# A change to a kernel

A Trainium2 kernel in raw Bass. Each change is traced through the code before it is run; then its result is given, and at the end why.

## The inputs

From the reference program:

~~~python
kernel_name = 'mk_adaln_d1_jaxref_r8_2b9be3'
~~~

The reference program's inputs, by name, type and shape:

~~~text
L0_attn_x: float32 [8, 512, 128]
L0_attn_Wq: float32 [128, 128]
L0_attn_bq: float32 [128]
L0_attn_Wk: float32 [128, 128]
L0_attn_bk: float32 [128]
L0_attn_Wv: float32 [128, 128]
L0_attn_bv: float32 [128]
L0_attn_Wp: float32 [128, 128]
L0_attn_bp: float32 [128]
L0_ffn_shared_gate: float32 [256, 128]
L0_ffn_shared_up: float32 [256, 128]
L0_ffn_shared_down: float32 [128, 256]
L0_ffn_gate_w: float32 [8, 128, 256]
L0_ffn_up_w: float32 [8, 128, 256]
L0_ffn_down_w: float32 [8, 256, 128]
L0_ffn_router_w: float32 [8, 128]
L0_ffn_routing_bias: float32 [8]
L0_c: float32 [8, 128]
L0_wmod: float32 [128, 768]
~~~

## The kernel

This version passes the check below. Parts that the changes do not touch are left out, as marked.

~~~python
from contextlib import ExitStack
import concourse.bass as bass
from concourse import mybir
ALU = mybir.AluOpType
ACT = mybir.ActivationFunctionType
AX_X = mybir.AxisListType.X
F32 = mybir.dt.float32
BF16 = mybir.dt.bfloat16
P = 128
B, T, C = 8, 512, 128
H = 16
DH = C // H
TT = T // P
HG = 4
G = H // HG
SLOTS = G * TT
# ... lines 17 to 19 left out
E, I = 8, 256
IC = I // P
PARTS = 3
PROD = PARTS * PARTS * DH
MROW = PROD
M_PARTS = 2
STACK = PROD + M_PARTS
ONES0 = 64
SCALE = float(DH) ** -0.5
EPS = 1e-5
U32 = mybir.dt.uint32
I32 = mybir.dt.int32
TOKENS = B * T
# ... lines 33 to 38 stand in the diff
FAR = 1 << 20
def adaln_block(nc: bass.Bass, x, Wq, bq, Wk, bk, Wv, bv, Wp, bp, sh_gate, sh_up, sh_down,
                gate_w, up_w, down_w, router_w, routing_bias, c, wmod, out):
    ctx = ExitStack()
    with ctx:
        def sb(name, shape, dt=F32):
            return ctx.enter_context(nc.sbuf_tensor(name, shape, dt))
        def psum(name, shape):
            return ctx.enter_context(nc.psum_tensor(name, shape, F32))
        def sem(name):
            return ctx.enter_context(nc.semaphore(name))
        st_bank = [psum(f"st{i}", [P, T]) for i in range(2)]
        mx_bank = [psum(f"mx{i}", [P, 2, T]) for i in range(2)]
        pv_bank = psum("pv", [P, T])
        misc = psum("misc", [P, T])
        misc_bf = misc[:, :].bitcast(BF16)
        qs = [sb(f"qs{i}", [P, H, T], BF16) for i in range(2)]
        ks = [sb(f"ks{i}", [P, H, T], BF16) for i in range(2)]
# ... lines 57 to 61 left out
        w_sgn = scratch[0][:, 0:4 * C].rearrange("p (i c) -> p i c", c=C)
        w_neg = scratch[0][:, 4 * C:8 * C].rearrange("p (i c) -> p i c", c=C)
        nat = scratch[0][:, 8 * C:14 * C].rearrange("p (j c) -> p j c", c=C)
        ident = sb("ident", [P, P])
        ident_bf = sb("ident_bf", [P, P], BF16)
        w_nat = sb("w_nat", [P, 4, C])
        alpha = sb("alpha", [P, 4])
        wT = sb("wT", [P, 4, C])
        bias_qkv = sb("bias_qkv", [P, 3])
# ... lines 71 to 79 left out
        hT = sb("hT", [P, T])
        qk_f = [sb(f"qk_f{i}", [P, T]) for i in range(2)]
        qk_r = sb("qk_r", [P, T])
        qk_parts = [sb(f"qk_parts{i}", [P, PARTS, T], BF16) for i in range(2)]
        neg_max = [sb(f"neg_max{i}", [P, HG, TT]) for i in range(2)]
        m_rows = [sb(f"m_rows{i}", [HG * TT, M_PARTS, P], BF16) for i in range(2)]
# ... lines 86 to 121 left out
        mv1 = sb("mv1", [P, TT, 2])
        rstd1 = sb("rstd1", [P, TT])
# ... lines 124 to 126 left out
        ve1 = sb("ve1", [P, TT])
        ve2 = sb("ve2", [P, TT])
        minus_half = sb("minus_half", [P, TT])
        ln2 = sb("ln2", [P, TT, C])
        rec = [sb(f"rec{i}", [P, K_TOP, TT, REC]) for i in range(2)]
        x1 = sb("x1", [P, B * TT, C])
# ... lines 133 to 144 left out
        digit = sb("digit", [P, RING])
        digits = sb("digits", [P, UNITS // RING, RING])
# ... lines 147 to 152 stand in the diff
        odd_q, odd_k = (b[1][:].rearrange("p h t -> p (h t)").bitcast(F32) for b in (qs, ks))
        xu = [odd_k[:, i * REC:(i + 1) * REC] for i in range(RING)]
# ... lines 155 to 163 left out
        results = [[(odd_q, odd_k)[b // (B // 2)][:, (2 * (b % (B // 2)) + k) * T:(2 * (b % (B // 2)) + k + 1) * T]
                    .rearrange("p (t c) -> p t c", t=TT) for k in range(K_TOP)] for b in range(B)]
        q_dram = [nc.dram_tensor(f"q_parts{i}", (PARTS, DH, H, T), BF16).ap() for i in range(2)]
        routed_dram = nc.dram_tensor("routed", (E * REGION + P, REC), F32).ap()
        result_dram = nc.dram_tensor("results", (K_TOP * TOKENS, C), F32).ap()
# ... lines 169 to 175 stand in the diff
        consts_ready = sem("consts_ready")
        setup_dve = sem("setup_dve")
# ... lines 178 to 180 left out
        stats1_ready = sem("stats1_ready")
        rstd1_ready = sem("rstd1_ready")
        ln1_ready = sem("ln1_ready")
        first_ready = sem("first_ready")
        rest_ready = sem("rest_ready")
        parts_ready = sem("parts_ready")
        q_stored = sem("q_stored")
        k_stored = sem("k_stored")
        key_ones = [sem(f"key_ones{i}") for i in range(2)]
        v_ready = [sem(f"v_ready{i}") for i in range(2)]
        var1_ready = sem("var1_ready")
# ... lines 192 to 206 left out
        stack_loaded = [[sem(f"stack_loaded{i}_{g}") for g in range(G)] for i in range(2)]
        misc_full = sem("misc_full")
        misc_free = sem("misc_free")
        mx_full = sem("mx_full")
        mx_free = sem("mx_free")
        m_row_loaded = [sem(f"m_row_loaded{i}") for i in range(2)]
# ... lines 213 to 254 left out
        gb_loaded = sem("gb_loaded")
        gate_chain = sem("gate_chain")
# ... lines 257 to 263 stand in the diff
        OF_BEFORE = ("y1", "yT", "out", "h2T", "lg", "rank")
        OF_AFTER = ("v", "ln1", "q", "k", "m0")
        FIRST = [u for n, slot in enumerate(AT_SLOT) for u in slot + ["rows"] * (n == 3) if u not in OF_BEFORE]
# ... lines 267 to 276 left out
            def plus(self, k):
                return Batch(self.const + k, self.it)
        def use(b, what):
            if b.const == -1:
                return BEFORE.index(what)
            if b.const == 0:
                return len(BEFORE) + FIRST.index(what)
            steady = len(BEFORE) + len(FIRST) + min(b.n - 1, B - 3) * len(STEADY)
            if b.const < B - 2:
                return steady + STEADY.index(what)
# ... lines 287 to 293 stand in the diff
        CHOOSE_STEPS = 2 + 2 * TT + 3 + 1
        AHEAD, B0, B1, B_LAST = Batch(-1), Batch(0), Batch(1), Batch(B - 1)
        def batches(body):
            body(B0, True, False)
# ... lines 298 to 302 left out
        def score_bank(b, n, hh):
            if wide(b, n) and hh >= 2:
                return mx_bank[1][:, hh % 2, :]
            return st_bank[hh % 2][:]
        def sum_bank(b):
            return mx_bank[b // 2 % 2][:, 1, :]
# ... lines 309 to 314 stand in the diff
                return [f], [f + 1, f + 2]
            f = 2 * (SLOTS * b.n + n + SLOTS // 2)
# ... lines 317 to 319 left out
        def all_stored(b, i):
            return (16 * PARTS, 16)[i] * (b.n + 2)
        def first_part(dve, b, i, done):
            if b.const > 0:
                dve.wait_ge((q_stored, k_stored)[i], all_stored(b.plus(-1), i))
            dve.wait_ge(misc_free, done + 1)
            dve.tensor_copy(qk_parts[i][:, 0, :], qk_f[i][:]).then_inc(first_ready, 1)
        def split_qk(eng, b, i):
            parts, f = qk_parts[i], qk_f[i]
            eng.wait_ge(first_ready, 2 * b.n + i + 1)
            if b.const > 0 or i > 0:
                eng.wait_ge(parts_ready, 2 * b.n + i)
            eng.tensor_tensor(qk_r[:], f[:], parts[:, 0, :], ALU.subtract).then_inc(rest_ready, 1)
            hold(eng, rest_ready, 4 * b.n + 2 * i + 1)
            eng.tensor_copy(parts[:, 1, :], qk_r[:]).then_inc(rest_ready, 1)
            eng.wait_ge(rest_ready, 4 * b.n + 2 * i + 2)
            eng.tensor_tensor(parts[:, 2, :], qk_r[:], parts[:, 1, :], ALU.subtract).then_inc(parts_ready, 1)
# ... lines 337 to 339 left out
        def fill_keys(eng, i):
            eng.memset(ks[i][ONES0:ONES0 + 32].rearrange("p h t -> p (h t)").bitcast(F32), two_ones).then_inc(key_ones[i], 1)
        def fill_values(eng, i):
            eng.memset(vs[i][:], 0.0).then_inc(v_cleared[i], 1)
            eng.wait_ge(v_cleared[i], 1)
            eng.memset(value_rows(i, 0)[:, :, :, DH], 1.0).then_inc(v_ready[i], 1)
            eng.memset(value_rows(i, 1)[:, :, :, DH], 1.0).then_inc(v_ready[i], 1)
        def hold(eng, sem_, value):
            eng.wait_ge(sem_, value)
            eng.sem_inc(held[eng.engine], 1)
# ... lines 350 to 352 left out
        def move_results(eng, half):
            for slot in range(RING):
                eng.wait_ge(yu_sent[slot], 16 * UNITS // RING)
            for b in range(B):
                eng.dma_start(results[b][half], result_v[:, half, b]).then_inc(results_loaded[b], 16)
            for place, b in enumerate(OUT_ORDER):
                if place % 2 != half:
                    continue
                eng.wait_ge(out_ready, place + 1)
                eng.dma_start(out_v[:, b], x1[:, TT * b:TT * (b + 1), :]).then_inc(out_stored, 16)
        block = ctx.enter_context(nc.Block())
        @block.sync
# ... lines 365 to 371 stand in the diff
            sp.dma_start(router_bias[:], routing_bias.partition_broadcast(P)).then_inc(small_loaded, 16)
            sp.dma_start(nat[:, 0:2, :], sh_gate.rearrange("(j p) c -> p j c", p=P)).then_inc(shared_loaded, 16)
            sp.dma_start(nat[:, 2:4, :], sh_up.rearrange("(j p) c -> p j c", p=P)).then_inc(shared_loaded, 16)
            sp.dma_start(nat[:, 4:6, :], sh_down.rearrange("c (j i) -> c j i", j=IC)).then_inc(shared_loaded, 16)
            def load_x(b):
                sp.wait_ge(ln1_ready, TT * b.n)
                sp.dma_start(x_in[:], x[bass.ds(b.n, 1)].rearrange("o (p t) c -> p (o t) c", p=P)).then_inc(x_in_loaded, 16)
            def store_parts(b, i):
# ... lines 380 to 382 left out
                sp.wait_ge(parts_ready, 2 * b.n + i + 1)
                if i == 0:
                    for j in range(PARTS):
                        sp.dma_start(q_dram[b.par][j].rearrange("d h t -> h d t"), qk_parts[0][:, j, :]).then_inc(q_stored, 16)
                else:
                    sp.dma_start(k_dram[b.par].rearrange("h d i t -> (h d) i t"), qk_parts[1][:]).then_inc(k_stored, 16)
# ... lines 389 to 392 left out
            def load_q_stack(b, g):
                if b.const >= 2:
                    hold(sp, pv_done, SLOTS * (b.n - 1))
                elif g == 0:
                    sp.wait_ge(key_ones[b.par], 1)
                if b.const > 0 or g > 0:
                    sp.wait_ge(q_stored, all_stored(b, 0))
                for i in range(PARTS):
# ... lines 401 to 414 stand in the diff
                sp.dma_start(gb_dram, mod_rows[:, 3, :]).then_inc(mod_stored, 16)
            def load_modulation(b):
# ... lines 417 to 424 left out
            def spread_max(b, g, done):
                sp.wait_ge(misc_free, done + 1)
                for k in range(M_PARTS):
                    sp.dma_start(qs[b.par][MROW + k:MROW + k + 1, HG * g:HG * (g + 1), :].rearrange("p h (t q) -> p (h t) q", t=TT),
                                 m_rows[g % 2][:, k, :]).then_inc(m_row_loaded[g % 2], 16)
# ... lines 430 to 433 left out
            load_x(B1)
            sp.wait_ge(parts_ready, 1)
# ... lines 436 to 446 stand in the diff
                spread_max(b, 1, use(b, "m1"))
                if not last:
                    load_stack(b.plus(1), 0)
                load_x_again(b)
                spread_max(b, 2, use(b, "m2"))
                if not last:
                    load_stack(b.plus(1), 1)
# ... lines 454 to 501 left out
            sp.wait_ge(q_stored, all_stored(B_LAST, 0))
            sp.wait_ge(k_stored, all_stored(B_LAST, 1))
        @block.gpsimd
        def _(pool):
            pool.memset(ident[:], 0.0).then_inc(setup_pool, 1)
            pool.wait_ge(setup_pool, 1)
            pool.affine_select(out=ident[:], in_=ident[:], compare_op=ALU.not_equal, fill=1.0, base=0,
                               pattern=[[-1, P]], channel_multiplier=1).then_inc(consts_ready, 1)
# ... lines 510 to 517 stand in the diff
            pool.sem_inc(rows_free, 2)
            pool.iota(expert_no[:], pattern=[[1, E]], base=0, channel_multiplier=0,
                      allow_small_or_imprecise_dtypes=True).then_inc(consts_ready, 1)
            pool.iota(next_row[0][:], pattern=[[REGION, E]], base=0, channel_multiplier=0,
# ... lines 522 to 527 left out
            pool.iota(first_row[:], pattern=[[REGION, E]], base=0, channel_multiplier=0,
                      allow_small_or_imprecise_dtypes=True).then_inc(consts_ready, 1)
            pool.iota(unit_start[:], pattern=[[P, UNITS]], base=0, channel_multiplier=0,
                      allow_small_or_imprecise_dtypes=True).then_inc(consts_ready, 1)
            pool.affine_select(out=earlier[:], in_=ones_bf[:, 0:E * E].rearrange("p (e f) -> p e f", e=E), compare_op=ALU.is_gt,
# ... lines 533 to 544 stand in the diff
                pool.tensor_tensor(bp_ga[:], bp_bc[:], ga, ALU.mult).then_inc(bp_ga_ready, 1)
                pool.tensor_tensor(wp_ga[:], wT[:, 3, :], ga, ALU.mult).then_inc(wp_ga_ready, 1)
                pool.wait_ge(bp_ga_ready, b.n + 1)
                pool.wait_ge(x_ep_loaded, 16 * (b.n + 1))
                pool.tensor_tensor(x_ep[:], x_ep[:], bp_ga[:].unsqueeze(1).to_broadcast([P, TT, C]),
                                   ALU.add).then_inc(xres_ready, 1)
            def modulate2(b):
                pool.wait_ge(ln2_ready, TT * (b.n + 1))
                pool.tensor_tensor(ln2[:], ln2[:], mod_now[b.par][:, 2:3, :].to_broadcast([P, TT, C]),
                                   ALU.mult).then_inc(h2_chain, 1)
                pool.wait_ge(h2_chain, b.n + 1)
                pool.wait_ge(rows_free, b.n + 1)
                for k in range(K_TOP):
                    pool.tensor_tensor(rec[b.par][:, k, :, 0:C], ln2[:],
                                       mod_now[b.par][:, 1:2, :].to_broadcast([P, TT, C]), ALU.add).then_inc(h2_ready, 1)
                pool.tensor_copy(rec[b.par][:, :, :, C + 1], home[:]).then_inc(home_ready, 1)
                hold(pool, home_ready, 2 * b.n + 1)
                pool.tensor_scalar(home[:], home[:], float(T), None, ALU.add).then_inc(home_ready, 1)
            def scatter(b):
                hold(pool, rows_ready, b.n + 1)
                for k in range(K_TOP):
                    for t in range(TT):
                        pool.indirect_dma_start(out=routed_dram, out_offset=bass.IndirectOffsetOnAxis(ap=row_u[:, k, t:t + 1], axis=0),
                                                in_=rec[b.par][:, k, t, :], in_offset=None).then_inc(scattered, 16)
# ... lines 569 to 580 stand in the diff
                if b.const < B - 2:
                    rstd(mv1, ve1, var1_ready, rstd1, rstd1_ready, stats1_ready, b.plus(2))
                if not first:
                    rstd(mv2, ve2, var2_ready, rstd2, rstd2_ready, stats2_ready, b.plus(-1))
# ... lines 585 to 605 left out
        def _(act):
# ... lines 607 to 609 left out
            act.wait_ge(misc_full, use(AHEAD, "c") + 1)
            act.activation(silu_T[:], misc[:, 0:B], ACT.Silu)
            act.activation(router_T[:], misc[:, B:B + E], ACT.Copy).then_inc(misc_free, 1)
            act.wait_ge(misc_full, use(AHEAD, "mod") + 1)
# ... lines 614 to 622 stand in the diff
                act.activation(hT[:], misc[:], ACT.Identity, bias=mod_T[:, 0, bass.ds(nb, 1)],
                               scale=mod_T[:, 1, bass.ds(nb, 1)]).then_inc(misc_free, 1)
            def evacuate_qk(b, i, done):
                act.wait_ge(misc_full, done + 1)
                if b.const > 0:
                    act.wait_ge(parts_ready, 2 * (b.n - 1) + i + 1)
                act.activation(qk_f[i][:], misc[:], ACT.Identity, bias=bias_qkv[:, i:i + 1]).then_inc(misc_free, 1)
            def evacuate_v(b, done):
                act.wait_ge(misc_full, done + 1)
                v = misc[:].rearrange("p (t r s d) -> p t r s d", r=2, s=HG, d=DH)
                act.activation(value_rows(b.par, 0)[:, :, :, 0:DH], v[:, :, 0], ACT.Copy)
                act.activation(value_rows(b.par, 1)[:, :, :, 0:DH], v[:, :, 1], ACT.Copy).then_inc(misc_free, 1)
            def exponentials(b, n):
# ... lines 636 to 638 left out
                for hh in range(HG):
                    act.wait_ge(st_full, HG * quad + hh + 1)
                    act.activation(pt[n % 2][:, hh, :], score_bank(b, n, hh), ACT.Exp, scale=SCALE).then_inc(exp_done, 1)
            def evacuate_y(b, g):
                act.wait_ge(pv_done, SLOTS * b.n + Y_SLOTS * (g + 1))
                act.activation(y_strips[:], pv_bank[:], ACT.Copy).then_inc(y_evacuated, 1)
            def evacuate_yT(done):
                act.wait_ge(misc_full, done + 1)
                act.activation(yT[:], misc[:], ACT.Identity, bias=bias_qkv[:, 2:3]).then_inc(misc_free, 1)
            def evacuate_h2T(b, done):
                act.wait_ge(misc_full, done + 1)
                act.activation(h2T_now[:], misc[:], ACT.Copy)
                act.activation(h2T[:, bass.ds(T * b.n, T)], misc[:], ACT.Copy).then_inc(misc_free, 1)
# ... lines 652 to 678 stand in the diff
                    if n == 0 and not first:
                        act.wait_ge(misc_full, use(b.plus(-1), "y0") + 1)
# ... lines 681 to 685 left out
                    if n == 3 and first:
                        act.wait_ge(misc_full, use(b, "rows") + 1)
                        act.activation(mod_rows.rearrange("p k c -> p (k c)"), misc[0:B, :], ACT.Copy).then_inc(misc_free, 1)
# ... lines 689 to 698 left out
                    if n == Y_SLOTS:
                        if not first:
                            act.wait_ge(misc_full, use(b, "y1") + 1)
# ... lines 702 to 705 left out
            def shared_silu(b, j):
# ... lines 707 to 709 left out
                act.activation(silu_s[:, j, :], mx_bank[j][:, 0, :], ACT.Silu).then_inc(s_silu, 1)
            act.wait_ge(misc_full, use(B_LAST, "y0") + 1)
# ... lines 712 to 734 left out
            def unit_y(u, slot, turn, wait):
# ... lines 736 to 738 left out
                act.activation(y_u[slot], (pv_bank, misc)[slot % 2][:, 0:C], ACT.Copy, scale=w_u[slot]).then_inc(yu_ready, 1)
# ... lines 740 to 759 left out
        def _(dve):
            def stats(src, st, mv, chain, ready, b):
                for t in range(TT):
                    dve.bn_stats(st[:, t, :], src(t)).then_inc(chain, 1)
                for t in range(TT):
                    hold(dve, chain, TT * b.n + t + 1)
                    dve.bn_aggr(mv[:, t, :], st[:, t, :]).then_inc(ready, 1)
            def normalise(src, mv, rstd_, rstd_ready, dst, ready, b):
                dve.wait_ge(rstd_ready, b.n + 1)
                for t in range(TT):
                    dve.tensor_scalar(dst[:, t, :], src(t), mv[:, t, 0:1], rstd_[:, t:t + 1], ALU.subtract,
                                      ALU.mult).then_inc(ready, 1)
# ... lines 772 to 788 stand in the diff
                return lambda t: x1[:, bass.ds(TT * b.n + t, 1), :].rearrange("p o c -> p (o c)")
            def stats2(b):
                stats(x1_tile(b), stats2_sb, mv2, stats2_chain, stats2_ready, b)
            def layer_norm2(b):
                normalise(x1_tile(b), mv2, rstd2, rstd2_ready, ln2, ln2_ready, b)
            def maxima(fills):
# ... lines 795 to 800 stand in the diff
                rows, nm = m_rows[g % 2], misc[0:HG * TT, 0:P]
                dve.wait_ge(misc_full, done + 1)
                if b.const > 0 or g >= 2:
                    dve.wait_ge(m_row_loaded[g % 2], ROW_DMAS * (2 * b.n + g // 2))
                dve.tensor_copy(rows[:, 0, :], nm).then_inc(m_chain, 1)
                dve.wait_ge(m_chain, G * b.n + g + 1)
                dve.tensor_tensor(rows[:, 1, :], nm, rows[:, 0, :], ALU.subtract).then_inc(misc_free, 1)
            def normalise_y(b, g, done):
                y = misc[:].rearrange("p (t s d) -> p t s d", t=TT, d=32)
                dve.wait_ge(misc_full, done + 1)
                dve.reciprocal(y_rden[:], y[:, :, :, DH:DH + V_STEP + 1:V_STEP]).then_inc(rden_ready, 1)
# ... lines 812 to 816 left out
                last.then_inc(misc_free, 1)
            def residual_sum(b, done):
                dve.wait_ge(xres_ready, b.n + 1)
                dve.wait_ge(misc_full, done + 1)
                dve.tensor_tensor(x1[:, bass.ds(TT * b.n, TT), :], misc[:].rearrange("p (t c) -> p t c", t=TT), x_ep[:],
                                  ALU.add).then_inc(misc_free, 1)
                hold(dve, misc_free, done + 1)
            def add_router_bias(b, done):
                dve.wait_ge(misc_full, done + 1)
                dve.tensor_tensor(logits[:], misc[:, 0:TT * E].rearrange("p (t e) -> p t e", t=TT),
                                  router_bias[:].unsqueeze(1).to_broadcast([P, TT, E]), ALU.add).then_inc(misc_free, 1)
# ... lines 828 to 839 left out
            def choose(b):
# ... lines 841 to 845 left out
                for k in range(K_TOP):
                    dve.tensor_tensor(rec[b.par][:, k, :, C], top_p[:, :, k], p_rsum[:], ALU.mult).then_inc(weights_ready, 1)
# ... lines 848 to 850 left out
                dve.tensor_tensor(marks[:, 0:TT, :], chosen[:, 0], chosen[:, 1], ALU.add).then_inc(marks_ready, 1)
            def assign_rows(b, done):
                now, nxt = next_row[b.par], next_row[1 - b.par]
                dve.wait_ge(misc_full, done + 1)
                dve.tensor_tensor(place[:], misc[:, 0:TT * E].rearrange("p (t e) -> p t e", t=TT),
                                  now[:].unsqueeze(1).to_broadcast([P, TT, E]), ALU.add).then_inc(rank_chain, 1)
                dve.tensor_tensor(nxt[:], now[:], misc[:, TT * E:(TT + 1) * E], ALU.add).then_inc(misc_free, 1)
                dve.wait_ge(rank_chain, 3 * b.n + 1)
                dve.tensor_tensor(picked[:], chosen[:], place[:].unsqueeze(1).to_broadcast([P, K_TOP, TT, E]),
                                  ALU.mult).then_inc(rank_chain, 1)
                dve.wait_ge(rank_chain, 3 * b.n + 2)
                dve.tensor_reduce(row_f[:], picked[:], AX_X, ALU.add).then_inc(rank_chain, 1)
# ... lines 863 to 865 left out
            def gate_modulation(done):
                dve.wait_ge(misc_free, done + 1)
                dve.tensor_scalar(mod_rows[:, 2, :], mod_rows[:, 2, :], 1.0, None, ALU.add).then_inc(gate_chain, 1)
                dve.tensor_scalar(gate_sign, gate_rows, 0.0, 2.0, ALU.is_ge, ALU.mult).then_inc(gate_chain, 1)
                dve.wait_ge(gate_chain, 2)
                dve.scalar_tensor_tensor(gate_rows, gate_rows, -1.0, gate_rows, ALU.mult, ALU.max).then_inc(gate_chain, 1)
                dve.wait_ge(gate_chain, 3)
# ... lines 873 to 889 stand in the diff
                    maxima(fills[0])
                    if n == 0 and first:
                        for i, w in enumerate("qk"):
                            first_part(dve, B1, i, use(AHEAD, w + "_1"))
# ... lines 894 to 1047 left out
            for b in OUT_ORDER:
                r = results[b][0]
                xb = x1[:, TT * b:TT * (b + 1), :]
                if b % 2 == 0:
                    dve.wait_ge(results_loaded[b], 16 * K_TOP)
                    dve.tensor_tensor(r, r, results[b][1], ALU.add).then_inc(out_chain, 1)
# ... lines 1054 to 1059 left out
                dve.tensor_tensor(r, total, gb_bc[:, b:b + 1, :].to_broadcast([P, TT, C]), ALU.mult).then_inc(out_chain, 1)
                chained += 1
                dve.wait_ge(out_chain, chained)
                dve.tensor_tensor(xb, xb, r, ALU.add).then_inc(out_ready, 1)
        @block.tensor
        def _(pe):
            def transposes(src):
                for t in range(TT):
                    last = pe.transpose(misc[:, t * P:(t + 1) * P], src(t), ident[:])
                return last
            def free(done):
                pe.wait_ge(misc_free, done)
            pe.wait_ge(consts_ready, 2)
            pe.wait_ge(c_loaded, 32)
            pe.transpose(misc[:, 0:B], c_nat[:], ident[0:B, 0:B])
            pe.transpose(misc[:, B:B + E], router_nat[:], ident[0:E, 0:E]).then_inc(misc_full, 1)
            free(use(AHEAD, "mod"))
            pe.wait_ge(wmod_loaded, 16)
            for j in range(2):
# ... lines 1079 to 1087 stand in the diff
                transposes(lambda t: ln1[:, t, :]).then_inc(misc_full, 1)
            def project(i, done):
                free(done)
                pe.matmul(misc[:], wT[:, i, :], hT[:], start=True, stop=True).then_inc(misc_full, 1)
            def project_v(done):
                free(done)
                for t in range(TT):
                    last = pe.matmul(misc[:, t * P:(t + 1) * P], hT[:, t * P:(t + 1) * P], wT[:, 2, :],
                                     start=True, stop=True)
                last.then_inc(misc_full, 1)
            def max_T(b, g, done):
                free(done)
                hold(pe, mx_free, 2 * HG * (G * b.n + g + 1))
                pe.transpose(misc[0:HG * TT, 0:P], neg_max[g % 2][:].rearrange("p h t -> p (h t)"), ident[:]).then_inc(misc_full, 1)
            def y_T(b, g, done):
                free(done)
                pe.wait_ge(y_evacuated, YG * b.n + g + 1)
                transposes(lambda t: y_strips[:, t * P:(t + 1) * P]).then_inc(misc_full, 1)
            def all_y_T(done):
                free(done)
                transposes(lambda t: y_tok[:, t, :]).then_inc(misc_full, 1)
            def project_out(b, done):
# ... lines 1110 to 1113 left out
                last.then_inc(misc_full, 1)
            def h2_T(b, done):
                free(done)
                pe.wait_ge(h2_ready, K_TOP * b.n + 1)
                transposes(lambda t: rec[b.par][:, 0, t, 0:C]).then_inc(misc_full, 1)
            def router_logits(done):
# ... lines 1120 to 1123 left out
                last.then_inc(misc_full, 1)
            def ranks(b, done):
                free(done)
                pe.wait_ge(marks_ready, b.n + 1)
                pe.matmul(misc[:, 0:(TT + 1) * E], earlier_token[:], marks[:].rearrange("p t e -> p (t e)"), start=True, stop=True)
                for t in range(TT):
                    last = pe.matmul(misc[:, (t + 1) * E:(TT + 1) * E], ones_bf[:],
                                     marks[:, t:t + 1, :].to_broadcast([P, TT - t, E]), start=False, stop=True,
                                     skip_group_check=True)
                last.then_inc(misc_full, 1)
# ... lines 1134 to 1139 stand in the diff
                    pe.wait_ge(mx_free, fill - 1)
                for t in range(2):
                    q0 = (2 * half + t) * P
                    last = pe.matmul(mx_bank[half][:, t, :], qs[b.par][0:PROD, h, q0:q0 + P], ks[b.par][0:PROD, h, :],
                                     start=True, stop=True)
                last.then_inc(mx_full, 1)
            def scores(b, n, hh):
                h, j = HG * (n // TT) + hh, n % TT
                fill = HG * (SLOTS * b.n + n) + hh
                if wide(b, n) and hh == 2 and n == SLOTS // 2:
                    pe.wait_ge(mx_free, 2 * HG * G * B)
                elif wide(b, n):
                    pe.wait_ge(exp_done, fill - HG + 1 + (n == SLOTS // 2 and hh < 2) * 2)
                elif b.const > 0 or n > 0 or hh >= 2:
                    pe.wait_ge(exp_done, fill - 1)
                pe.matmul(score_bank(b, n, hh), ks[b.par][0:STACK, h, j * P:(j + 1) * P], qs[b.par][0:STACK, h, :],
                          start=True, stop=True).then_inc(st_full, 1)
            def products(b, n):
                g, j = n // TT, n % TT
                quad = SLOTS * b.n + n
                pe.wait_ge(exp_done, HG * (quad + 1))
                if n % Y_SLOTS == 0 and (b.const > 0 or g > 0):
                    pe.wait_ge(y_evacuated, YG * b.n + g // 2)
                for hh in range(HG):
# ... lines 1164 to 1175 stand in the diff
                for j in range(count):
                    last = pe.transpose(misc[:, j * P:(j + 1) * P], nat[:, first + j, :], ident[:])
                last.then_inc(misc_full, 1)
            def modulation_rows(done):
                free(done)
                pe.matmul(misc[0:B, :], silu_T[:], wmod_sb[:, 2 * C:6 * C], start=True, stop=True).then_inc(misc_full, 1)
# ... lines 1182 to 1191 stand in the diff
            def between(b, n, first, last):
                if n in m_slots(first):
# ... lines 1194 to 1212 left out
                if n == 14 and b.const < B - 2:
                    project(1, use(b, "k"))
            def body(b, first, last):
                for n in range(SLOTS):
                    g, j = n // TT, n % TT
# ... lines 1218 to 1223 stand in the diff
                        max_scores(*fill_of(f))
                    between(b, n, first, last)
# ... lines 1226 to 1364 left out
~~~

## The check

Each version is built for the chip and then run in the instruction-level simulator with its race detector on. The run must end, and the outputs must be finite and agree with the reference within bounds. A version can fail by a data race, a semaphore race, a deadlock, NaN or inf, wrong values, a read of memory that it has not written, or a refusal by the build. The simulator fills memory that was never written with NaN and refuses most reads of bytes that still belong to an earlier tile.

## Change 1, to the kernel above

~~~diff
--- before.py
+++ after.py
@@ -33,6 +33,8 @@
 K_TOP = 2
 REC = C + 2
 REGION = TOKENS + P
+DIRECT = 2
+DIRECT_FILLS = DIRECT * 2 * HG
 UNITS = K_TOP * TOKENS // P + E
 RING = 8
 WRING = 4
@@ -147,6 +149,9 @@
         packed_f = sb("packed_f", [P, UNITS // RING])
         turn_experts = sb("turn_experts", [P, UNITS // RING], I32)
         end_row = sb("end_row", [P, E], I32)
+        bias_direct = sb("bias_direct", [P, DIRECT, 2])
+        x1_flat = x1[:].rearrange("p r c -> p (r c)")
+        direct = [[x1_flat[:, (DIRECT * i + g) * T:(DIRECT * i + g + 1) * T] for g in range(DIRECT)] for i in range(2)]
         silu_s = pt[0][:, 0:IC, :]
         act_s = pt[1][:].rearrange("p (b j) t -> p b j t", b=2)
         gated = pt[0][:, 2, :].rearrange("p (t c) -> p t c", t=TT)
@@ -169,7 +174,9 @@
         mod_dram = nc.dram_tensor("mod_rows", (B, 3, C), F32).ap()
         gb_dram = nc.dram_tensor("gb_rows", (B, C), F32).ap()
         k_dram = [nc.dram_tensor(f"k_parts{i}", (H, DH, PARTS, T), BF16).ap() for i in range(2)]
-        w_loaded = sem("w_loaded")
+        w_loaded = [sem(f"w_loaded{i}") for i in range(2)]
+        first_full = sem("first_full")
+        first_done = sem("first_done")
         small_loaded = sem("small_loaded")
         c_loaded = sem("c_loaded")
         wmod_loaded = sem("wmod_loaded")
@@ -257,7 +264,7 @@
         gates_ready = sem("gates_ready")
         held = {e: sem(f"held_{n}") for n, e in (("sp", nc.sync.engine), ("pool", nc.gpsimd.engine), ("dve", nc.vector.engine),
                                                  ("pe", nc.tensor.engine))}
-        BEFORE = ["c", "mod", "wT", "ln1_0", "q_0", "k_0", "v_0", "ln1_1", "q_1", "k_1", "shared1", "shared2", "m0"]
+        BEFORE = ["c", "mod", "ln1_0", "q_0", "k_0", "v_0", "ln1_1", "q_1", "k_1", "shared1", "shared2", "m0"]
         AT_SLOT = [["v"], ["m1"], ["y1"], ["yT"], ["out"], ["m2"], [], ["ln1"], ["q"], ["m3"], ["h2T"], ["y0"],
                    ["lg", "m0"], [], ["k"], ["rank"]]
         STEADY = [u for slot in AT_SLOT for u in slot]
@@ -287,7 +294,7 @@
             if b.const == B - 2:
                 return steady + NEXT_TO_LAST.index(what)
             return steady + len(NEXT_TO_LAST) + LAST.index(what)
-        FIRST_FILLS, CATCH_UP = 10, 6
+        FIRST_FILLS, CATCH_UP = 11, 5
         ROW_DMAS = 16 * M_PARTS
         STACK_DMAS = 16 * 2 * PARTS
         BATCH_ROWS = 16 * K_TOP * TT
@@ -309,6 +316,8 @@
         def fill_of(f):
             b, g = f // (2 * HG * G), f // (2 * HG) % G
             return Batch(b), g, f // 2 % HG, f % 2
+        def direct_fill(f):
+            return f // (2 * HG), f // TT % 2, f % TT
         def fills_at(b, n):
             if b.const == 0 and n < CATCH_UP:
                 f = FIRST_FILLS + 3 * n
@@ -365,7 +374,7 @@
         def _(sp):
             sp.dma_start(x_in[:], x[0].rearrange("(p t) c -> p t c", p=P)).then_inc(x_in_loaded, 16)
             for i, w in enumerate((Wq, Wk, Wv, Wp)):
-                sp.dma_start(w_nat[:, i, :], w).then_inc(w_loaded, 16)
+                sp.dma_start(w_nat[:, i, :], w).then_inc(w_loaded[i // 2], 16)
             for i, v in enumerate((bq, bk, bv)):
                 sp.dma_start(bias_qkv[:, i:i + 1], v.rearrange("(p o) -> p o", o=1)).then_inc(small_loaded, 16)
             sp.dma_start(bp_bc[:], bp.partition_broadcast(P)).then_inc(small_loaded, 16)
@@ -401,14 +410,18 @@
                     sp.dma_start(qs[b.par][i:PROD:PARTS, HG * g:HG * (g + 1), :],
                                  q_dram[b.par].rearrange("j d h t -> (j d) h t")[:, HG * g:HG * (g + 1), :]
                                  ).then_inc(stack_loaded[b.par][g], 16)
-            def load_stack(b, g):
-                load_q_stack(b, g)
-                sp.wait_ge(k_stored, all_stored(b, 1))
+            def load_k_stack(b, g):
+                sp.wait_ge(k_stored, 16 if b.const == 0 and g == 0 else all_stored(b, 1))
                 for j in range(PARTS):
                     r = j * PARTS * DH
                     sp.dma_start(ks[b.par][r:r + PARTS * DH, HG * g:HG * (g + 1), :],
                                  k_dram[b.par].rearrange("h d i t -> (d i) h t")[:, HG * g:HG * (g + 1), :]
                                  ).then_inc(stack_loaded[b.par][g], 16)
+            def load_stack(b, g):
+                load_q_stack(b, g)
+                load_k_stack(b, g)
+            def store_k_heads(h0, h1):
+                sp.dma_start(k_dram[0][h0:h1].rearrange("h d i t -> (h d) i t"), qk_parts[1][DH * h0:DH * h1]).then_inc(k_stored, 16)
             def store_modulation():
                 sp.wait_ge(gates_ready, 1)
                 sp.dma_start(mod_dram, mod_rows[:, 0:3, :]).then_inc(mod_stored, 16)
@@ -436,11 +449,14 @@
             store_q_heads(0, HG)
             sp.wait_ge(q_stored, 16 * PARTS)
             load_q_stack(B0, 0)
+            sp.wait_ge(parts_ready, 2)
+            store_k_heads(0, HG)
             store_q_heads(HG, H)
-            for g in range(1, G):
+            store_k_heads(HG, H)
+            load_k_stack(B0, 0)
+            load_x(B1.plus(1))
+            for g in (2, 1, 3):
                 load_stack(B0, g)
-            load_x(B1.plus(1))
-            spread_max(B0, 0, use(AHEAD, "m0"))
             for i in range(2):
                 store_parts(B1, i)
             def body(b, first, last):
@@ -510,8 +526,15 @@
             pool.wait_ge(consts_ready, 1)
             pool.tensor_copy(ident_bf[:], ident[:]).then_inc(consts_ready, 1)
             pool.memset(minus_half[:], -0.5).then_inc(setup_pool, 1)
+            fill_values(pool, 0)
+            def rstd(mv, ve, ve_ready, out_, ready, stats_ready, b):
+                hold(pool, stats_ready, TT * (b.n + 1))
+                pool.tensor_scalar(ve[:], mv[:, :, 1], EPS, None, ALU.add).then_inc(ve_ready, 1)
+                pool.wait_ge(ve_ready, b.n + 1)
+                pool.tensor_tensor(out_[:], ve[:], minus_half[:], ALU.pow).then_inc(ready, 1)
             pool.memset(ones_bf[:], 1.0).then_inc(setup_pool, 1)
             pool.wait_ge(setup_pool, 3)
+            rstd(mv1, ve1, var1_ready, rstd1, rstd1_ready, stats1_ready, B0)
             pool.affine_select(out=earlier_token[:], in_=ones_bf[:], compare_op=ALU.is_gt, fill=0.0, base=0,
                                pattern=[[1, P]], channel_multiplier=-1).then_inc(consts_ready, 1)
             pool.memset(marks[:], 0.0).then_inc(consts_ready, 1)
@@ -533,12 +556,6 @@
                                fill=0.0, base=0, pattern=[[1, E], [-1, E]], channel_multiplier=0).then_inc(consts_ready, 1)
             pool.iota(home[:], pattern=[[TOKENS, K_TOP], [1, TT]], base=0, channel_multiplier=TT,
                       allow_small_or_imprecise_dtypes=True).then_inc(setup_pool, 1)
-            fill_values(pool, 0)
-            def rstd(mv, ve, ve_ready, out_, ready, stats_ready, b):
-                hold(pool, stats_ready, TT * (b.n + 1))
-                pool.tensor_scalar(ve[:], mv[:, :, 1], EPS, None, ALU.add).then_inc(ve_ready, 1)
-                pool.wait_ge(ve_ready, b.n + 1)
-                pool.tensor_tensor(out_[:], ve[:], minus_half[:], ALU.pow).then_inc(ready, 1)
             def residual(b):
                 ga = mod_now[b.par][:, 0, :]
                 pool.wait_ge(mod_loaded[b.par], 16 * (b.half + 1))
@@ -569,12 +586,12 @@
                 pool.wait_ge(scattered, BATCH_ROWS * (b.n + 1))
                 pool.sem_inc(rows_free, 1)
             pool.wait_ge(setup_pool, 4)
-            rstd(mv1, ve1, var1_ready, rstd1, rstd1_ready, stats1_ready, B0)
-            pool.wait_ge(ln1_ready, TT)
+            pool.wait_ge(setup_dve, 5)
             fill_keys(pool, 1)
             pool.wait_ge(key_ones[1], 1)
+            rstd(mv1, ve1, var1_ready, rstd1, rstd1_ready, stats1_ready, B1)
+            split_qk(pool, B0, 1)
             fill_values(pool, 1)
-            rstd(mv1, ve1, var1_ready, rstd1, rstd1_ready, stats1_ready, B1)
             split_qk(pool, B1, 0)
             split_qk(pool, B1, 1)
             def body(b, first, last):
@@ -614,9 +631,6 @@
             act.activation(mod_T[:, 0, :], misc[:, 0:B], ACT.Identity)
             act.activation(mod_T[:, 1, :], misc[:, B:2 * B], ACT.Identity, bias=1.0).then_inc(misc_free, 1)
             act.wait_ge(misc_free, use(AHEAD, "mod") + 1)
-            act.wait_ge(misc_full, use(AHEAD, "wT") + 1)
-            act.activation(wT[:].rearrange("p i c -> p (i c)"), misc[:], ACT.Copy).then_inc(misc_free, 1)
-            act.wait_ge(small_loaded, 80)
             def project_in(b, done):
                 act.wait_ge(misc_full, done + 1)
                 nb = b.n % B
@@ -652,27 +666,40 @@
             def exp_minus_logits(b, done):
                 act.wait_ge(misc_free, done + 1)
                 act.activation(probs[:], logits[:], ACT.Exp, scale=-1.0).then_inc(sig_exp, 1)
+            def evacuate_wT(i, done):
+                act.wait_ge(first_full, done)
+                act.activation(wT[:, i:i + 2, :].rearrange("p i c -> p (i c)"), st_bank[0][:, i * C:(i + 2) * C],
+                               ACT.Copy).then_inc(first_done, 1)
+            def evacuate_direct(i, g, done):
+                act.wait_ge(first_full, done)
+                act.activation(direct[i][g], (pv_bank, st_bank[1])[i][:], ACT.Identity,
+                               bias=bias_direct[:, g, i:i + 1]).then_inc(first_done, 1)
             project_in(B0, use(AHEAD, "ln1_0"))
-            for i, w in enumerate("qk"):
-                evacuate_qk(B0, i, use(AHEAD, w + "_0"))
+            act.wait_ge(first_full, 1)
+            act.activation(bias_direct[:].rearrange("p g i -> p (g i)"), st_bank[1][:, 0:2 * DIRECT], ACT.Copy).then_inc(first_done, 1)
+            evacuate_wT(0, 2)
+            act.wait_ge(small_loaded, 80)
+            evacuate_qk(B0, 0, use(AHEAD, "q_0"))
+            act.wait_ge(first_done, 1)
+            evacuate_direct(1, 0, 3)
+            evacuate_direct(0, 0, 4)
+            evacuate_qk(B0, 1, use(AHEAD, "k_0"))
+            evacuate_wT(2, 5)
             act.wait_ge(v_ready[0], 2)
             evacuate_v(B0, use(AHEAD, "v_0"))
-            act.wait_ge(parts_ready, 2)
-            act.dma_start(k_dram[0][0:HG].rearrange("h d i t -> (h d) i t"), qk_parts[1][0:HG * DH]).then_inc(k_stored, 16)
+            evacuate_direct(1, 1, 6)
+            evacuate_direct(0, 1, 7)
             project_in(B1, use(AHEAD, "ln1_1"))
-            act.wait_ge(key_ones[0], 1)
-            act.wait_ge(k_stored, 16)
-            for j in range(PARTS):
-                r = j * PARTS * DH
-                act.dma_start(ks[0][r:r + PARTS * DH, 0:HG, :], k_dram[0].rearrange("h d i t -> (d i) h t")[:, 0:HG, :]
-                              ).then_inc(stack_loaded[0][0], 16)
-            act.dma_start(k_dram[0][HG:H].rearrange("h d i t -> (h d) i t"), qk_parts[1][HG * DH:P]).then_inc(k_stored, 16)
             for i, w in enumerate("qk"):
                 evacuate_qk(B1, i, use(AHEAD, w + "_1"))
             act.wait_ge(misc_full, use(AHEAD, "shared1") + 1)
             act.activation(shared_w[:].rearrange("p j i -> p (j i)"), misc[:], ACT.Copy).then_inc(misc_free, 1)
             act.wait_ge(misc_full, use(AHEAD, "shared2") + 1)
             act.activation(shared_down[:].rearrange("p j c -> p (j c)"), misc[:, 0:IC * C], ACT.Copy).then_inc(misc_free, 1)
+            act.wait_ge(misc_free, use(AHEAD, "m0") + 1)
+            for k in range(M_PARTS):
+                act.dma_start(qs[0][MROW + k:MROW + k + 1, 0:HG, :].rearrange("p h (t q) -> p (h t) q", t=TT),
+                              m_rows[0][:, k, :]).then_inc(m_row_loaded[0], 16)
             def body(b, first, last):
                 for n in range(SLOTS):
                     exponentials(b, n)
@@ -772,17 +799,18 @@
             def stats1(b):
                 dve.wait_ge(x_in_loaded, 16 * (b.n + 1))
                 stats(lambda t: x_in[:, t, :], stats1_sb, mv1, stats1_chain, stats1_ready, b)
-            stats1(B0)
-            dve.wait_ge(w_loaded, 64)
-            dve.tensor_reduce(alpha[:], w_nat[:], AX_X, ALU.add, apply_absolute_value=True).then_inc(setup_dve, 1)
-            dve.tensor_scalar(w_sgn, w_nat[:], 0.0, None, ALU.is_gt)
-            dve.tensor_scalar(w_neg, w_nat[:], 0.0, None, ALU.is_lt).then_inc(setup_dve, 1)
-            dve.wait_ge(setup_dve, 2)
-            dve.tensor_tensor(w_sgn, w_sgn, w_neg, ALU.subtract).then_inc(setup_dve, 1)
-            dve.wait_ge(setup_dve, 3)
-            for i in range(4):
-                dve.tensor_scalar(w_nat[:, i, :], w_sgn[:, i, :], alpha[:, i:i + 1], 1.0 / C, ALU.mult,
-                                  ALU.mult).then_inc(setup_dve, 1)
+            def clean_weights(i):
+                pair, base = slice(i, i + 2), 5 * (i // 2)
+                dve.wait_ge(w_loaded[i // 2], 32)
+                dve.tensor_reduce(alpha[:, pair], w_nat[:, pair, :], AX_X, ALU.add, apply_absolute_value=True).then_inc(setup_dve, 1)
+                dve.tensor_scalar(w_sgn[:, pair, :], w_nat[:, pair, :], 0.0, None, ALU.is_gt)
+                dve.tensor_scalar(w_neg[:, pair, :], w_nat[:, pair, :], 0.0, None, ALU.is_lt).then_inc(setup_dve, 1)
+                dve.wait_ge(setup_dve, base + 2)
+                dve.tensor_tensor(w_sgn[:, pair, :], w_sgn[:, pair, :], w_neg[:, pair, :], ALU.subtract).then_inc(setup_dve, 1)
+                dve.wait_ge(setup_dve, base + 3)
+                for j in (i, i + 1):
+                    dve.tensor_scalar(w_nat[:, j, :], w_sgn[:, j, :], alpha[:, j:j + 1], 1.0 / C, ALU.mult,
+                                      ALU.mult).then_inc(setup_dve, 1)
             def layer_norm1(b):
                 normalise(lambda t: x_in[:, t, :], mv1, rstd1, rstd1_ready, ln1, ln1_ready, b)
             def x1_tile(b):
@@ -795,6 +823,11 @@
                 for f in fills:
                     b, g, hh, half = fill_of(f)
                     dve.wait_ge(mx_full, f + 1)
+                    if f < DIRECT_FILLS:
+                        g, pair, t = direct_fill(f)
+                        dve.tensor_reduce(neg_max[g][:, 2 * pair:2 * pair + 2, t], mx_bank[half][:], AX_X, ALU.max,
+                                          negate=True).then_inc(mx_free, 1)
+                        continue
                     dve.tensor_reduce(neg_max[g % 2][:, hh, 2 * half:2 * half + 2], mx_bank[half][:], AX_X, ALU.max,
                                       negate=True).then_inc(mx_free, 1)
             def split_max(b, g, done):
@@ -873,17 +906,19 @@
                 dve.tensor_scalar(gate_rows, gate_rows, 0.25, None, ALU.max).then_inc(gate_chain, 1)
                 dve.wait_ge(gate_chain, 4)
                 dve.scalar_tensor_tensor(gate_rows, gate_sign, -1.0, gate_rows, ALU.add, ALU.mult).then_inc(gates_ready, 1)
+            fill_keys(dve, 0)
+            stats1(B0)
             layer_norm1(B0)
-            fill_keys(dve, 0)
+            clean_weights(0)
+            clean_weights(2)
             stats1(B1)
             first_part(dve, B0, 0, use(AHEAD, "q_0"))
             split_qk(dve, B0, 0)
             layer_norm1(B1)
             first_part(dve, B0, 1, use(AHEAD, "k_0"))
-            split_qk(dve, B0, 1)
-            maxima(range(FIRST_FILLS - 1))
+            maxima(range(FIRST_FILLS - 2))
             split_max(B0, 0, use(AHEAD, "m0"))
-            maxima(range(FIRST_FILLS - 1, FIRST_FILLS))
+            maxima(range(FIRST_FILLS - 2, FIRST_FILLS))
             def body(b, first, last):
                 for n in range(SLOTS):
                     fills = fills_at(b, n)
@@ -1079,9 +1114,6 @@
                 last = pe.matmul(misc[:, j * B:(j + 1) * B], wmod_sb[:, j * C:(j + 1) * C], silu_T[:],
                                  start=True, stop=True)
             last.then_inc(misc_full, 1)
-            free(use(AHEAD, "wT"))
-            pe.wait_ge(setup_dve, 7)
-            transposes(lambda i: w_nat[:, i, :]).then_inc(misc_full, 1)
             def ln1_T(b, done):
                 free(done)
                 pe.wait_ge(ln1_ready, TT * (b.n + 1))
@@ -1134,6 +1166,18 @@
             def max_scores(b, g, hh, half):
                 h = HG * g + hh
                 fill = 2 * HG * (G * b.n + g) + 2 * hh + half
+                if fill < DIRECT_FILLS:
+                    g, pair, t = direct_fill(fill)
+                    if fill % (2 * HG) == 0:
+                        pe.wait_ge(first_done, (4, 7)[g])
+                    if fill >= 2:
+                        pe.wait_ge(mx_free, fill - 1)
+                    for u in range(2):
+                        rows = slice(32 * (2 * pair + u), 32 * (2 * pair + u) + DH)
+                        last = pe.matmul(mx_bank[half][:, u, :], direct[0][g][rows, t * P:(t + 1) * P], direct[1][g][rows, :],
+                                         start=True, stop=True)
+                    last.then_inc(mx_full, 1)
+                    return
                 if hh == 0 and half == 0:
                     pe.wait_ge(stack_loaded[b.par][g], STACK_DMAS * (b.half + 1))
                 if b.const > 0 or g > 0 or hh > 0:
@@ -1164,12 +1208,35 @@
                     last = pe.matmul(pv_bank[32 * hh:32 * (hh + 1), :], vs[b.par][:, j, HG * g + hh, :], pt[n % 2][:, hh, :],
                                      start=(n % Y_SLOTS == 0), stop=(n % Y_SLOTS == Y_SLOTS - 1))
                 last.then_inc(pv_done, 1)
+            def weights_T(i):
+                pe.wait_ge(setup_dve, 5 * (i // 2 + 1))
+                for j in (i, i + 1):
+                    last = pe.transpose(st_bank[0][:, j * P:(j + 1) * P], w_nat[:, j, :], ident[:])
+                last.then_inc(first_full, 1)
+            def spread_bias():
+                pe.wait_ge(small_loaded, 80)
+                for g in range(DIRECT):
+                    for hh in range(HG):
+                        h = DH * (HG * g + hh)
+                        last = pe.matmul(st_bank[1][32 * hh:32 * (hh + 1), 2 * g:2 * g + 2], ident[:, h:h + 32], bias_qkv[:, 0:2],
+                                         start=True, stop=True)
+                last.then_inc(first_full, 1)
+            def project_direct(i, g, done):
+                pe.wait_ge(first_done, done)
+                for hh in range(HG):
+                    h = DH * (HG * g + hh)
+                    last = pe.matmul((pv_bank, st_bank[1])[i][32 * hh:32 * (hh + 1), :], wT[:, i, h:h + 32], hT[:],
+                                     start=True, stop=True)
+                last.then_inc(first_full, 1)
             ln1_T(B0, use(AHEAD, "ln1_0"))
+            spread_bias()
+            weights_T(0)
+            pe.wait_ge(first_done, 2)
             project(0, use(AHEAD, "q_0"))
+            project_direct(1, 0, 1)
+            project_direct(0, 0, 2)
             project(1, use(AHEAD, "k_0"))
-            project_v(use(AHEAD, "v_0"))
-            ln1_T(B1, use(AHEAD, "ln1_1"))
-            project(0, use(AHEAD, "q_1"))
+            weights_T(2)
             def shared_T(done, first, count):
                 free(done)
                 pe.wait_ge(shared_loaded, 48)
@@ -1182,10 +1249,21 @@
             for fill in range(FIRST_FILLS):
                 max_scores(*fill_of(fill))
                 if fill == 1:
+                    pe.wait_ge(first_done, 5)
+                    project_v(use(AHEAD, "v_0"))
+                if fill == 2:
+                    project_direct(1, 1, 3)
+                if fill == 3:
+                    project_direct(0, 1, 4)
+                if fill == 4:
+                    ln1_T(B1, use(AHEAD, "ln1_1"))
+                if fill == 5:
+                    project(0, use(AHEAD, "q_1"))
+                if fill == 6:
                     project(1, use(AHEAD, "k_1"))
-                if fill == 2:
+                if fill == 7:
                     shared_T(use(AHEAD, "shared1"), 0, 4)
-                if fill == 3:
+                if fill == 8:
                     shared_T(use(AHEAD, "shared2"), 4, IC)
                 if fill == 9:
                     max_T(B0, 0, use(AHEAD, "m0"))
@@ -1218,6 +1296,8 @@
                     fills = fills_at(b, n)
                     if j == 0:
                         pe.wait_ge(m_row_loaded[g % 2], ROW_DMAS * (2 * b.n + g // 2 + 1))
+                        if b.const == 0 and g < DIRECT:
+                            pe.wait_ge(stack_loaded[0][g], STACK_DMAS)
                     scores(b, n, 0)
                     scores(b, n, 1)
                     for f in fills[0]:
~~~

### Trace

1. Hunks in order.
- Constants: `DIRECT = 2`, `DIRECT_FILLS = 16`.
- Buffers: new `bias_direct`, and `direct`, four 512-column views of `x1`.
- Semaphores: `w_loaded` split in two; `first_full` and `first_done` added.
- `BEFORE` loses "wT"; `FIRST_FILLS, CATCH_UP = 11, 5`; `direct_fill` added.
- SP: weight loads spread over two semaphores; `load_k_stack` split off with a wait of 16 for batch 0, group 0; `store_k_heads` added; the prologue now issues both k stores, the group 0 k load, `load_x(B2)`, and groups 2, 1, 3.
- Pool: `fill_values(pool, 0)` and `rstd` earlier, `setup_dve >= 5` wait, `split_qk(B0, 1)` taken over.
- ACT: new evacuations through `st_bank` and `pv_bank`; k-store DMAs removed; the m0 spread DMAs added.
- DVE: weights cleaned in pairs, `fill_keys(dve, 0)` first, direct reductions.
- PE: direct projections and scores, interleaved misc uses, stack waits for groups 0 and 1.

2. Fill schedule. The prologue does fills 0..10, then slots n = 0..4 give 11..25 by three. At n = 5 the formula `2 * (0 + 5 + 8)` gives 26. No fill is skipped or repeated.

3. Misc order. PE issues ln1_0, q_0, k_0, then v_0 (fill 1), ln1_1 (4), q_1 (5), k_1 (6), shared1 (7), shared2 (8), m0 (9). That equals `BEFORE` after c and mod. ACT consumes them in the same order, and DVE takes m0 by `split_max`. The numbering closes.

4. `first_full` and `first_done`. PE increments: bias 1, weights 0/1 2, direct k g0 3, direct q g0 4, weights 2/3 5, k g1 6, q g1 7. ACT waits for 1 to 7 in that order and increments in that order. Does PE overwrite a bank under a read? `project_direct(1, 0, 1)` writes `st_bank[1]` after the bias read. `project_direct(0, 0, 2)` uses the unused `pv_bank`. `weights_T(2)` writes `st_bank[0]` after `first_done >= 2`. `project_direct(1, 1, 3)` and `(0, 1, 4)` wait for their previous readers. Scores reach these banks after fill 8 has waited for 7. No bank conflict follows.

5. Direct operands. Head `HG*g+hh` starts at column `8*(4g+hh)`, at most 56, so `h:h+32` ends at 88. Four outputs at partitions 0, 32, 64, 96 write all 128 rows. Bias columns `2g:2g+2` write four columns, exactly what `bias_direct` reads. The score operands both start at 0, 32, 64 or 96 with eight rows, a legal row tile. The two row tiles in one fill write different `u` banks, and reuse waits for `mx_free >= fill - 1`. For fill 0, 5 and 15 `direct_fill` gives (0,0,0), (0,1,1), (1,1,3). The reduction reads [P, 2, 512] and writes [P, 2], covering each pair and tile once.

6. Aliasing in `x1`. The four views use 2048 of 4096 columns. Residual sums for B0 occur in B1's body, while direct fills end at 15 in slot 1. DVE has waited for their `mx_full` before it writes `x1`. This closes.

7. Maximum handoff. DVE reduces fills 0..8, while max_T after fill 9 needs `mx_free >= 8`. Fill 10 needs 9. `split_max` then receives misc_full, and DVE reduces 9 and 10 into `neg_max[1]`. Neither wait is circular. ACT spreads m0 after `misc_free`, giving `m_row_loaded[0] = 32`, which slot 0 waits for.

8. Weight cleaning. Pair one takes `setup_dve` through 1, 2, 3, 5; pair two through 6, 7, 8, 10. The waits 2, 3, 7, 8 match, and PE waits for 5 and 10. Each `w_loaded` wait takes both DMAs on that semaphore, so its full 32 leaves no ambiguous completion. `small_loaded >= 80` likewise covers all five loads.

9. Pool and splits. Pool needs `rest_ready` 3 for the second B0 split, after DVE produced 2. Its `parts_ready` becomes 2. ACT's second B1 evacuation waits for that, and Pool does not depend on that evacuation before making it. Layer norm B1 needs `rstd1_ready` 2, issued by Pool after `stats1_ready` 8. No cycle appears. Whether the `setup_dve >= 5` wait protects an alias in the scratch buffers depends on lines left out.

10. Key initialization. `fill_keys(dve, 0)` writes rows 64 to 95. The k load overlaps rows 64 to 71. SP's `load_q_stack(B0, 0)` waits for `key_ones[0]` before SP reaches the k load, so the removed ACT wait is replaced.

11. The key stores are next. SP executes:
`store_k_heads(0, HG)`
`store_q_heads(HG, H)`
`store_k_heads(HG, H)`
`load_k_stack(B0, 0)`
Each key store has `.then_inc(k_stored, 16)`. The first writes `k_dram[0][0:4]`, the second `[4:16]`. Then `sp.wait_ge(k_stored, 16 if b.const == 0 and g == 0 else all_stored(b, 1))` waits for 16. The total outstanding is 32. Does anything retire the first store before the second is issued? `wait_ge(parts_ready, 2)` precedes both and concerns their source only; no `k_stored` wait lies between them.

12. Could queue order identify the first sixteen increments? The Trainium skill's page "DMA: Bandwidth & Descriptors" says completion is not FIFO per issuing engine, and that engine completions of a later DMA can fill the count meant for an earlier one. So 16 can consist of some increments from heads 0..3 and some from heads 4..15. The load then reads `[:, 0:HG, :]` of `k_dram[0]`, perhaps before every head 0..3 write landed. The removed ACT sequence was different: it issued the first store, waited for `k_stored >= 16`, and only then issued the second. The overlap is new.

13. Does another wait repair it? `load_q_stack(B0, 0)` ran before these stores, and nothing in `load_k_stack` waits for another DMA. Later groups wait for 32, but the group 0 load has already been issued. q_stored avoids this: 48 is waited for before its second set is issued, then the full 96 is required. `stack_loaded[0][0]` itself needs 96 for six DMAs, which cannot establish validity of the k source.

14. Ranking: arithmetic, bank reuse and the handshakes close. The key-store wait is ambiguous on every build, since two unordered DMAs can both meet its threshold. The possible DRAM race is the consequence of that same ambiguous wait; a detector should first meet it as a semaphore race at group 0's wait. The forecast is a semaphore race.

Verdict before the run: it fails with a semaphore race (chance of passing: 13 in 100).

### Result

The version failed with a semaphore race.

~~~text
SemaphoreRace: SP (I-83) waits for semaphore $119 k_stored >= 16, which can be met by SP (I-77) (incremented it to 16) and also by SP (I-81) (incremented it to 32): on hardware the wait may pass after either.
~~~

## Trying a fix

Steps 11 to 13 found it: I-77 and I-81 are the stores of `store_k_heads(0, HG)` and `store_k_heads(HG, H)`, both in flight at the wait for `k_stored >= 16`. The second store must be issued after that wait; moving `load_k_stack(B0, 0)` ahead achieves this.

~~~diff
--- before.py
+++ after.py
@@ -453,6 +453,6 @@
             store_k_heads(0, HG)
             store_q_heads(HG, H)
+            load_k_stack(B0, 0)
             store_k_heads(HG, H)
-            load_k_stack(B0, 0)
             load_x(B1.plus(1))
             for g in (2, 1, 3):
~~~

Only the first key store can meet the wait for 16; the second store follows it in SP's order and still brings `k_stored` to 32 before groups 2, 1 and 3 load. The load reads heads 0..3 while the store writes 4..15, so they do not overlap. No count changes. The remaining risk is a fault hidden behind this one, such as an alias of the scratch buffers in left-out lines near `setup_dve >= 5`. Passing is likely. Chance of passing: 86 in 100.

The patched version passed the check.

The run confirms that the reordering clears the semaphore race and that no other fault shows in the check; the patched version was not run on a chip. It cures the fault: SP issues the second key store after the wait for 16. What it gives up is the overlap of the two key stores. The try's "must be issued after that wait" is too strict: a `k_stored` wait of 16 just before `store_k_heads(HG, H)` would order the second store's increment after the first's, and the group 0 load could then stay where it was. No run tested that.

## Why change 1 failed

An increment that a wait does not count is safe when it is ordered after that wait, or after the increments that the wait counted. The second store's increment was ordered after neither. On a chip the group 0 load could read `k_dram[0]` for heads 0 to 3 before they land; such a failure was not run. Before the change, ACT waited for `k_stored` 16 before it issued the second store.

The trace in hindsight. Steps 11 to 13 decided it and hold. Step 14 ranked the ambiguous wait ahead of the DRAM race that follows from it, and the message agrees. Step 9 left open what `setup_dve >= 5` protects in the scratch buffers, which rests on left-out lines, and step 6 places the B0 residual sum in a body whose lines are partly left out. The failing run settles neither. The patched version's pass shows no fault at either place, in the simulator only. The DRAM race of step 12 goes away with the same reordering.

To carry over. When stores share a semaphore, list at each partial wait the increments that it does not count. Each must be ordered after that wait or after the increments that it counts; the order in which one queue issues the stores gives neither.
